# A change to a kernel

A Trainium2 kernel in Tile. Each change is traced through the code before it is run; then its result is given, and at the end why.

## The inputs

From the reference program:

~~~python
kernel_name = 'mk_prb_d2_jaxref_r8_0c3c84'
~~~

The reference program's inputs, by name, type and shape:

~~~text
L0_attn_x: float32 [8, 512, 128]
L0_attn_Q: float32 [64, 128, 16]
L0_attn_K: float32 [64, 128, 16]
L0_attn_V: float32 [64, 128, 16]
L0_attn_W: float32 [128, 64, 16]
L0_ffn_router_weight: float32 [32, 128]
L0_ffn_e_score_bias: float32 [32]
L0_ffn_gate_up_proj: float32 [32, 128, 128]
L0_ffn_down_proj: float32 [32, 128, 64]
L0_ffn_shared_gate_w: float32 [128, 128]
L0_ffn_shared_up_w: float32 [128, 128]
L0_ffn_shared_down_w: float32 [128, 128]
L1_attn_norm_w: float32 [128]
L1_attn_Wq: float32 [128, 128]
L1_attn_Wk: float32 [128, 64]
L1_attn_Wv: float32 [128, 64]
L1_attn_Wo: float32 [128, 128]
L1_attn_gate: float32 []
L1_attn_log_temperature: float32 []
L1_ffn_qweights: int32 [6, 128, 128]
L1_ffn_scales: float32 [6, 128, 8]
L1_ffn_biases: float32 [6, 128]
L1_ffn_lora_a: float32 [6, 32, 128]
L1_ffn_lora_b: float32 [6, 128, 32]
L1_ffn_ln_gamma: float32 [3, 128]
L1_ffn_ln_beta: float32 [3, 128]
~~~

## The kernel

This version passes the check below. Parts that the changes do not touch are left out, as marked.

~~~python
import math
from contextlib import ExitStack, contextmanager
import concourse.bass as bass
import concourse.tile as tile
from concourse import mybir
from concourse._compat import with_exitstack
from concourse.masks import make_causal_mask, make_identity
F32 = mybir.dt.float32
I32 = mybir.dt.int32
AF = mybir.ActivationFunctionType
ALU = mybir.AluOpType
AX = mybir.AxisListType
P = 128
B, L, D = 8, 512, 128
NT = L // P
TT = B * NT
LN_EPS = 1e-5
H0, DK0 = 16, 64
NPAIR = H0 // 2
# ... lines 20 to 22 left out
H1, KV1, DK1 = 4, 2, 32
RMS_EPS = 1e-6
L2_EPS2 = 1e-24
NBLK, GROUP, RANK = 3, 16, 32
MASKED = -1.0e30
HUGE = 3.0e38
@with_exitstack
def kernel_body(ctx: ExitStack, tc: tile.TileContext, a: dict, out: bass.AP):
    nc = tc.nc
    const = ctx.enter_context(tc.tile_pool(name="const", bufs=1))
    work = ctx.enter_context(tc.tile_pool(name="work", bufs=2))
    small = ctx.enter_context(tc.tile_pool(name="small", bufs=6))
    banks = {}
    @contextmanager
    def psum(**bufs):
        assert sum(bufs.values()) <= 8
        with tc.tile_pool(name="ps", bufs=1, space=bass.MemoryType.PSUM) as pool:
            outer, banks["pool"], banks["bufs"] = dict(banks), pool, bufs
            yield
            banks.clear()
            banks.update(outer)
    def bank(tag, name):
        return banks["pool"].tile([P, 512], F32, tag=tag, name=name, bufs=banks["bufs"][tag])
    def bank_a(name):
        return bank("a", name)
    def bank_b(name):
        return bank("b", name)
    def bank_c(name):
        return bank("c", name)
    x_b, x_in = [], a["x"].rearrange("b (t p) d -> b p t d", p=P)
    for b in range(B):
        t = const.tile([P, NT, D], F32, name=f"x_{b}", tag=f"x_{b}")
        nc.sync.dma_start(out=t, in_=x_in[b])
        x_b.append(t)
    def load(name, shape, src, dtype=F32, pool=const, eng=None):
# ... lines 58 to 64 stand in the diff
    wv = load("wv", [P, H0 * DK0], a["V"], pool=w0)
    wz = load("wz", [P, NPAIR, D], a["W"].rearrange("(c p) d -> p c d", p=P), pool=w0)
    wr = load("wr", [P, E], a["router"], pool=w0)
    ebias = load("ebias", [P, E], a["ebias"].partition_broadcast(P), pool=w0)
    wsgu = load("wsgu", [P, 2, P], a["shared_gu"], pool=w0)
    wsd = load("wsd", [P, D], a["shared_down"], pool=w0)
    norm_w = load("norm_w", [P, 1], a["norm_w"])
    wqkv_in = load("wqkv", [P, 256], a["wqkv"])
    wo = load("wo", [P, D], a["wo"])
    gate = load("gate", [P, 1], a["gate"].partition_broadcast(P))
    logt = load("logt", [P, 1], a["logt"].partition_broadcast(P))
    qw = load("qw", [P, 2 * NBLK, D], a["qweights"].rearrange("n o d -> o n d"), I32)
    qs = load("qs", [P, 2 * NBLK, D // GROUP], a["scales"].rearrange("n o g -> o n g"))
    la = load("la", [RANK, 2 * NBLK, D], a["lora_a"].rearrange("n r d -> r n d"))
    lbt = load("lbt", [RANK, 2 * NBLK, D], a["lora_b"].rearrange("n r o -> r n o"))
    bias_row = load("bias_row", [1, 2 * NBLK, D], a["biases"].unsqueeze(0))
    bias_col = load("bias_col", [P, 2 * NBLK], a["biases_t"])
    gamma = load("gamma", [P, NBLK], a["gamma"])
    beta = load("beta", [P, NBLK], a["beta"])
    ident = const.tile([P, P], F32, name="ident")
    make_identity(nc, ident)
    mask = const.tile([P, L], F32, name="mask")
    nc.gpsimd.memset(mask, 0.0)
# ... lines 88 to 95 stand in the diff
        if lower is None:
            nc.vector.tensor_scalar(t, src, scale, eps, ALU.mult, ALU.add)
        else:
            nc.vector.tensor_scalar(t, src, scale, lower, ALU.mult, ALU.max)
        nc.gpsimd.tensor_tensor(dst, t, neg_half[:, :n], ALU.pow)
    def ln_stats(rows):
        n = len(rows)
        mv = small.tile([P, n, 2], F32, name="mv", tag="mv")
        for t, r in enumerate(rows):
            st = small.tile([P, 6], F32, name="bn", tag="bn")
            nc.vector.bn_stats(st, r)
            nc.vector.bn_aggr(mv[:, t, :], st)
        rstd = small.tile([P, n], F32, name="rstd", tag="rstd")
        inv_sqrt(rstd, mv[:, :, 1], 1.0, LN_EPS)
        return mv, rstd
    def normalised(dst, src, mv, rstd, t):
        nc.vector.tensor_scalar(
            dst, src, mv[:, t, 0:1], rstd[:, t : t + 1], ALU.subtract, ALU.mult
        )
    def transposed(dst, src, copy):
        ps = bank_b("tp")
# ... lines 117 to 161 stand in the diff
    for b in range(B):
        mv, rstd = ln_stats([x_b[b][:, t, :] for t in range(NT)])
        xn = work.tile([P, NT, D], F32, name="xn", tag="xn", bufs=2)
        for t in range(NT):
            normalised(xn[:, t, :], x_b[b][:, t, :], mv, rstd, t)
        xt = w0.tile([P, L], F32, name=f"xnT_{b}", tag=f"xnT_{b}")
        transposed(xt, xn, nc.scalar.copy)
        xnT.append(xt)
    comb = w0.tile([P, TT, E], F32, name="comb")
    with tc.tile_pool(name="route", bufs=1) as rp:
        ex = rp.tile([P, TT, E], F32, name="ex")
        half = TT // 2
        for g in range(2):
            lg = bank_b("lg").rearrange("p (t e) -> p t e", e=E)
            for t in range(half):
                b, tb = divmod(g * half + t, NT)
                nc.tensor.matmul(
                    lg[:, t, :], lhsT=xnT[b][:, tb * P : (tb + 1) * P], rhs=wr,
                    start=True, stop=True,
                )
            mx = rp.tile([P, half], F32, name="mx", tag="mx", bufs=2)
            nc.vector.tensor_reduce(mx, lg, AX.X, ALU.max)
            nc.vector.tensor_tensor(
                ex[:, g * half : (g + 1) * half, :], lg,
                mx[:, :, None].to_broadcast([P, half, E]), ALU.subtract,
            )
        nc.scalar.activation(ex, ex, AF.Exp)
        rs = rp.tile([P, TT], F32, name="rs")
        nc.vector.tensor_reduce(rs, ex, AX.X, ALU.add)
        nc.vector.reciprocal(rs, rs)
        rw = rp.tile([P, TT, E], F32, name="rw")
        nc.vector.tensor_tensor(rw, ex, rs[:, :, None].to_broadcast([P, TT, E]), ALU.mult)
        cor = rp.tile([P, TT, E + 2], F32, name="cor")
        nc.gpsimd.memset(cor, NEG_PAD)
        nc.vector.tensor_tensor(
            cor[:, :, :E], rw, ebias[:, None, :].to_broadcast([P, TT, E]), ALU.add
# ... lines 198 to 206 left out
        nc.vector.tensor_tensor(rw, rw, ex, ALU.mult)
        ts = rp.tile([P, TT], F32, name="ts")
        nc.vector.tensor_reduce(ts, rw, AX.X, ALU.add)
        nc.vector.tensor_scalar_max(ts, ts, 1e-12)
        nc.vector.reciprocal(ts, ts)
        nc.vector.tensor_tensor(comb, rw, ts[:, :, None].to_broadcast([P, TT, E]), ALU.mult)
    stage.close()
    STEPS = ((3,), (2, 0), (1,))
    N0 = B * NPAIR
    load_of = {"dve": 0.0, "act": 0.0}
    def evacuate(dst, src, n, scale=None):
        dve, act = 0.16 + n * 1.04e-3, 0.2 + n * 0.75e-3
        if load_of["dve"] + dve <= load_of["act"] + act:
            load_of["dve"] += dve
            if scale is None:
                nc.vector.tensor_copy(dst, src)
            else:
                nc.vector.tensor_scalar_mul(dst, src, scale)
        else:
            load_of["act"] += act
            if scale is None:
                nc.scalar.copy(dst, src)
            else:
                nc.scalar.mul(dst, src, scale)
    sums = tc.tile_pool(name="sums", bufs=1, space=bass.MemoryType.DRAM)
    with (
        tc.tile_pool(name="att0", bufs=2) as ap,
        sums as dram,
        psum(s=3, t=2, y=1, m=2),
        tc.manual_schedule(),
    ):
        qk, vals, probs, pts, ssums, yts, scores = {}, {}, {}, {}, {}, {}, {}
        def project_qk(n, which):
            b, c = divmod(n, NPAIR)
            ps = bank("m", "qk_ps")
            w = (wq, wk)[which]
            nc.tensor.matmul(
                ps, lhsT=w[:, c * P : (c + 1) * P], rhs=xnT[b], start=True, stop=True
            )
            t = ap.tile([P, L], F32, name="qkT", tag=f"qkT{which}")
            evacuate(t, ps, L, None if which else 1.0 / D)
            qk[n, which] = t
        def project_v(b, g, t):
            if t == 0:
                vals[b, g] = ap.tile([P, NT, 512], F32, name="vs", tag="vs")
            ps = bank("m", "v_ps")
            nc.tensor.matmul(
                ps, lhsT=xnT[b][:, t * P : (t + 1) * P], rhs=wv[:, g * 512 : (g + 1) * 512],
                start=True, stop=True,
            )
            evacuate(vals[b, g][:, t, :], ps, 512)
        def spans(step):
            off = 0
            for i in STEPS[step]:
                yield i, off, (i + 1) * P
                off += (i + 1) * P
        def scores_of(n, step):
            qT, kT = qk[n, 0], qk[n, 1]
            sc = [bank("s", "sc") for _ in range(2)]
            for i, off, w in spans(step):
                for j in range(2):
                    r = slice(j * DK0, (j + 1) * DK0)
                    nc.tensor.matmul(
                        sc[j][:, off : off + w], lhsT=qT[r, i * P : (i + 1) * P],
                        rhs=kT[r, :w], start=True, stop=True,
                    )
            neg = ap.tile([P, 2, L], F32, name="neg", tag="neg")
            nmax = small.tile([P, 4], F32, name="nmax", tag="nmax")
            for k, (i, off, w) in enumerate(spans(step)):
                for j in range(2):
                    nc.vector.tensor_tensor_reduce(
                        out=neg[:, j, off : off + w], in0=sc[j][:, off : off + w],
                        in1=mask[:, L - w :], scale=-1.0, scalar=HUGE, op0=ALU.add,
                        op1=ALU.min, accum_out=nmax[:, 2 * k + j : 2 * k + j + 1],
                    )
                    load_of["dve"] += 0.24 + w * 1.06e-3
            scores[n, step] = neg, nmax
        def exponentials(n, step):
            b, c = divmod(n, NPAIR)
            if (c, step) == (0, 0):
                ssums[b] = ap.tile([P, 2, NPAIR, NT], F32, name="ssum", tag="ssum")
            neg, nmax = scores.pop((n, step))
            pr = ap.tile([P, 2, L], F32, name="pr", tag="pr")
            for k, (i, off, w) in enumerate(spans(step)):
                for j in range(2):
                    nc.scalar.activation(
                        pr[:, j, off : off + w], neg[:, j, off : off + w], AF.Exp,
                        bias=nmax[:, 2 * k + j : 2 * k + j + 1], scale=-1.0,
                        accum_out=ssums[b][:, j, c, i : i + 1],
                    )
                    load_of["act"] += 0.46 + w * 0.86e-3
            probs[n, step] = pr
        def transposes(n, step):
            if step == 0:
                pts[n] = ap.tile([P, 2, 4 * NT, P], F32, name="pT", tag="pT")
            pr, pt = probs.pop((n, step)), pts[n]
            blocks = 2 if step == 2 else 4
            first = STEPS[step][0]
            tp = [bank("t", "pt_ps") for _ in range(1 if step == 2 else 2)]
            for j in range(2):
                ps, at = (tp[0], j * 2) if step == 2 else (tp[j], 0)
                for k in range(blocks):
                    nc.tensor.transpose(
                        ps[:, (at + k) * P : (at + k + 1) * P], pr[:, j, k * P : (k + 1) * P],
                        ident,
                    )
                if step != 2:
                    evacuate(
                        pt[:, j, first :: NT, :], ps.rearrange("p (k q) -> p k q", q=P), 512
                    )
            if step == 2:
                evacuate(
                    pt[:, :, first : first + 2 * NT : NT, :],
                    tp[0].rearrange("p (j k q) -> p j k q", j=2, q=P), 512,
                )
        def values(n):
            b, c = divmod(n, NPAIR)
            pt, vs = pts.pop(n), vals[b, c // 4]
            y = bank("y", "yps")
            for k, lo, hi, i in ((0, 1, 4, 1), (0, 14, 15, 0), (1, 5, 8, 1), (2, 10, 12, 2), (3, 15, 16, 3)):
                for j in range(2):
                    h = (2 * c + j) % 8
                    nc.tensor.matmul(
                        y[j * DK0 : (j + 1) * DK0, i * P : (i + hi - lo) * P],
                        lhsT=vs[:, k, h * DK0 : (h + 1) * DK0],
                        rhs=pt[:, j, lo:hi, :].rearrange("p s q -> p (s q)"),
                        start=(lo == 1), stop=(k == NT - 1),
                    )
            yts[n] = ap.tile([P, L], F32, name="yT", tag="yT", bufs=12)
            evacuate(yts[n], y, L)
        def divisors(b):
            rinv = ap.tile([P, 2 * NPAIR * NT], F32, name="rinv", tag="rinv")
            nc.vector.reciprocal(rinv, ssums.pop(b).rearrange("p j c i -> p (j c i)"))
            ps = bank("m", "rT_ps")
            nc.tensor.transpose(ps[: 2 * NPAIR * NT, :P], rinv, ident)
            rT = ap.tile([2 * NPAIR * NT, P], F32, name="rT", tag="rT")
            nc.vector.tensor_copy(rT, ps[: 2 * NPAIR * NT, :P])
            rows = dram.tile([2, NPAIR * NT * P], F32, name=f"rows_{b}", tag=f"rows_{b}")
            nc.sync.dma_start(out=rows.rearrange("j (r q) -> (j r) q", q=P), in_=rT)
            rb = ap.tile([P, NPAIR, L], F32, name="rb", tag="rb", bufs=1)
# ... lines 347 to 351 left out
            for c in range(NPAIR):
                yt = yts[b * NPAIR + c]
                nc.gpsimd.tensor_tensor(yt, yt, rb[:, c, :], ALU.mult)
        def output(b):
            z = bank("m", "z").rearrange("p (t d) -> p t d", d=D)
            for t in range(NT):
                for c in range(NPAIR):
                    nc.tensor.matmul(
                        z[:, t, :], lhsT=yts[b * NPAIR + c][:, t * P : (t + 1) * P],
                        rhs=wz[:, c, :], start=(c == 0), stop=(c == NPAIR - 1),
                    )
            for c in range(NPAIR):
                del yts[b * NPAIR + c]
            nc.vector.scalar_tensor_tensor(x_b[b], z, 1.0 / H0, x_b[b], ALU.mult, ALU.add)
            load_of["dve"] += 0.75
        def other(tick):
            n, k = divmod(tick, 3)
            b, c = divmod(n, NPAIR)
# ... lines 370 to 374 left out
            elif b + 1 < B:
                project_v(b + 1, 0, c - 4)
            if b > 0 and (c, k) == (3, 0):
                output(b - 1)
# ... lines 379 to 382 left out
        scores_of(0, 0)
        for tick in range(3 * N0 + 3):
            if tick + 1 < 3 * N0:
                scores_of(*divmod(tick + 1, 3))
            if tick < 3 * N0:
                exponentials(*divmod(tick, 3))
            if 0 < tick <= 3 * N0:
                transposes(*divmod(tick - 1, 3))
            if tick < 3 * N0:
                other(tick)
            if tick >= 4 and (tick - 4) % 3 == 0:
                n = (tick - 4) // 3
                values(n)
# ... lines 396 to 407 stand in the diff
                acc = bank_c("acc")[:, :D]
                for g in range(4):
                    gs = slice(g * 512, (g + 1) * 512)
                    g_ps = bank_a("g_ps")
                    nc.tensor.matmul(g_ps, lhsT=tok, rhs=wgu[:, 0, gs], start=True, stop=True)
                    u_ps = bank_a("u_ps")
                    nc.tensor.matmul(u_ps, lhsT=tok, rhs=wgu[:, 1, gs], start=True, stop=True)
                    hm = mp.tile([P, 8, I_E], F32, name="hm", tag="hm")
                    hf = hm.rearrange("p e i -> p (e i)")
                    nc.scalar.activation(hf, g_ps, AF.Silu)
                    ce = comb[:, b * NT + t, g * 8 : (g + 1) * 8]
                    nc.gpsimd.tensor_tensor(
                        hm, hm, ce[:, :, None].to_broadcast([P, 8, I_E]), ALU.mult
                    )
                    nc.vector.tensor_tensor(hf, hf, u_ps, ALU.mult)
                    hT = mp.tile([P, 512], F32, name="hT", tag="hT")
                    transposed(
                        hT, hf.rearrange("p (c f) -> p c f", f=P),
                        nc.vector.tensor_copy if g % 2 else nc.scalar.copy,
                    )
                    for c in range(4):
                        nc.tensor.matmul(
                            acc, lhsT=hT[:, c * P : (c + 1) * P], rhs=wdn[:, 4 * g + c, :],
                            start=(g == 0 and c == 0), stop=False,
                        )
                s_ps = bank_a("s_ps")
                nc.tensor.matmul(
                    s_ps[:, :256], lhsT=tok, rhs=wsgu.rearrange("p k f -> p (k f)"),
                    start=True, stop=True,
                )
                sh = mp.tile([P, P], F32, name="sh", tag="sh")
                nc.scalar.activation(sh, s_ps[:, :P], AF.Silu)
                nc.vector.tensor_tensor(sh, sh, s_ps[:, P:256], ALU.mult)
                sT_ps = bank_b("sT_ps")
                nc.tensor.transpose(sT_ps[:, :P], sh, ident)
                sT = mp.tile([P, P], F32, name="sT", tag="sT")
# ... lines 444 to 591 stand in the diff
    from concourse.bass_utils import run_bass_kernel_spmd
    i = {k: np.asarray(v) for k, v in inputs.items()}
    gu = i["L0_ffn_gate_up_proj"].reshape(E, 2, I_E, D)
    laid = {
        "x": i["L0_attn_x"],
        "Q": i["L0_attn_Q"].transpose(1, 2, 0).reshape(D, -1),
        "K": i["L0_attn_K"].transpose(1, 2, 0).reshape(D, -1),
        "V": i["L0_attn_V"].transpose(1, 2, 0).reshape(D, -1),
        "W": i["L0_attn_W"].transpose(2, 1, 0).reshape(-1, D),
        "router": i["L0_ffn_router_weight"].T,
        "ebias": i["L0_ffn_e_score_bias"],
# ... lines 603 to 606 left out
        "norm_w": i["L1_attn_norm_w"].reshape(D, 1),
        "wqkv": np.concatenate([i["L1_attn_Wq"], i["L1_attn_Wk"], i["L1_attn_Wv"]], 1),
        "wo": i["L1_attn_Wo"],
        "gate": i["L1_attn_gate"].reshape(1),
        "logt": i["L1_attn_log_temperature"].reshape(1),
# ... lines 612 to 617 left out
        "gamma": i["L1_ffn_ln_gamma"].T,
        "beta": i["L1_ffn_ln_beta"].T,
# ... lines 620 to 622 left out
    for name, v in laid.items():
        v = np.ascontiguousarray(v)
        arrays[f"in_{name}"] = v
        args[name] = nc.dram_tensor(
            f"in_{name}", v.shape, mybir.dt.from_np(v.dtype), kind="ExternalInput"
        ).ap()
    out = nc.dram_tensor("out_0", (B, L, D), F32, kind="ExternalOutput").ap()
# ... lines 630 to 633 left out
~~~

## The check

Each version is built for the chip and then run in the instruction-level simulator with its race detector on. The run must end, and the outputs must be finite and agree with the reference within bounds. A version can fail by a data race, a semaphore race, a deadlock, NaN or inf, wrong values, a read of memory that it has not written, or a refusal by the build. The simulator fills memory that was never written with NaN and refuses most reads of bytes that still belong to an earlier tile. Tile gives a tile its slot at its first write; tiles of one tag take their slots in the order in which the code first writes them, while other ready work may be reordered; a deadlock over slots is found when the kernel is built.

## Change 1, to the kernel above

~~~diff
--- before.py
+++ after.py
@@ -58,7 +58,7 @@
         t = pool.tile(shape, dtype, name=f"{name}_sb", tag=f"{name}_sb", bufs=1)
         (eng or nc.scalar).dma_start(out=t, in_=src)
         return t
-    layer0 = ExitStack()
+    layer0, layer1 = ExitStack(), ExitStack()
     w0 = layer0.enter_context(tc.tile_pool(name="w0", bufs=1))
     wq = load("wq", [P, H0 * DK0], a["Q"], pool=w0)
     wk = load("wk", [P, H0 * DK0], a["K"], pool=w0)
@@ -88,8 +88,6 @@
     make_causal_mask(nc, mask[:, L - P :], MASKED)
     neg_half = const.tile([P, 32], F32, name="neg_half")
     nc.gpsimd.memset(neg_half, -0.5)
-    ones_row = const.tile([1, P], F32, name="ones_row")
-    nc.gpsimd.memset(ones_row, 1.0)
     def inv_sqrt(dst, src, scale, eps, lower=None):
         n = src.free_size()
         t = small.tile([P, n], F32, name="isq", tag="isq")
@@ -117,45 +115,6 @@
         for t in range(NT):
             nc.tensor.transpose(ps[:, t * P : (t + 1) * P], src[:, t, :], ident)
         copy(dst, ps)
-    def attention(heads, y, work):
-        nh, dv = len(heads), y.shape[2] // len(heads)
-        yps = bank_c("yps").rearrange("p (i j v) -> p i j v", i=NT, j=nh)
-        ssum = small.tile([P, NT, nh], F32, name="ssum", tag="ssum")
-        for i in range(NT):
-            n = (i + 1) * P
-            for j, (qT, kT, v) in enumerate(heads):
-                sc = bank_a("sc")
-                nc.tensor.matmul(
-                    sc[:, :n], lhsT=qT[:, i * P : n], rhs=kT[:, :n], start=True, stop=True
-                )
-                neg = work.tile([P, L], F32, name="neg", tag="neg")
-                nmax = small.tile([P, 1], F32, name="nmax", tag="nmax")
-                nc.vector.tensor_tensor_reduce(
-                    out=neg[:, :n], in0=sc[:, :n], in1=mask[:, L - n :], scale=-1.0,
-                    scalar=HUGE, op0=ALU.add, op1=ALU.min, accum_out=nmax,
-                )
-                pr = work.tile([P, L], F32, name="pr", tag="pr")
-                nc.scalar.activation(
-                    pr[:, :n], neg[:, :n], AF.Exp, bias=nmax, scale=-1.0,
-                    accum_out=ssum[:, i, j : j + 1],
-                )
-                pt_ps = bank_b("pt_ps")
-                for k in range(i + 1):
-                    ks = slice(k * P, (k + 1) * P)
-                    nc.tensor.transpose(pt_ps[:, ks], pr[:, ks], ident)
-                pt = work.tile([P, L], F32, name="pt", tag="pt")
-                nc.vector.tensor_copy(pt[:, :n], pt_ps[:, :n])
-                for k in range(i + 1):
-                    nc.tensor.matmul(
-                        yps[:, i, j, :], lhsT=pt[:, k * P : (k + 1) * P], rhs=v(k),
-                        start=(k == 0), stop=(k == i),
-                    )
-        rinv = small.tile([P, NT, nh], F32, name="rinv", tag="rinv")
-        nc.vector.reciprocal(rinv, ssum)
-        nc.vector.tensor_tensor(
-            y.rearrange("p i (j v) -> p i j v", j=nh), yps,
-            rinv[:, :, :, None].to_broadcast([P, NT, nh, dv]), ALU.mult,
-        )
     stage = ExitStack()
     stage.enter_context(psum(b=4))
     xnT = []
@@ -396,12 +355,129 @@
                 if n % NPAIR == NPAIR - 1:
                     divisors(n // NPAIR)
         output(B - 1)
-    with tc.tile_pool(name="moe", bufs=3) as mp, psum(a=4, b=2, c=2):
+    xnT1 = [None] * B
+    w1 = ctx.enter_context(tc.tile_pool(name="w1", bufs=1, side="right"))
+    pp = layer1.enter_context(tc.tile_pool(name="prep1", bufs=1, side="right"))
+    heads1, vals1, scores, probs, pts, ssums, yts = {}, {}, {}, {}, {}, {}, {}
+    nqk = H1 + KV1
+    def transposed1(src, name, pool, bufs=1):
+        ps = bank("m", "tp")
+        for t in range(NT):
+            nc.tensor.transpose(ps[:, t * P : (t + 1) * P], src[:, t, :], ident)
+        dst = pool.tile([P, L], F32, name=name, tag=name, bufs=bufs)
+        evacuate(dst, ps, L)
+        return dst
+    def prepared(b):
+        mv = small.tile([P, NT, 2], F32, name="mv1", tag="mv1")
+        for t in range(NT):
+            st = small.tile([P, 6], F32, name="bn", tag="bn")
+            nc.vector.bn_stats(st, x_b[b][:, t, :])
+            nc.vector.bn_aggr(mv[:, t, :], st)
+        load_of["dve"] += 1.8
+        rstd = small.tile([P, NT], F32, name="rstd1", tag="rstd1")
+        inv_sqrt(rstd, mv[:, :, 1], 1.0, LN_EPS)
+        yield
+        xn = pp.tile([P, NT, D], F32, name="xn1", tag="xn1", bufs=2)
+        nc.gpsimd.tensor_tensor(
+            xn, x_b[b], mv[:, :, 0:1].to_broadcast([P, NT, D]), ALU.subtract
+        )
+        nc.gpsimd.tensor_tensor(
+            xn, xn, rstd[:, :, None].to_broadcast([P, NT, D]), ALU.mult
+        )
+        ms = small.tile([P, NT], F32, name="ms", tag="ms")
+        nc.vector.tensor_tensor(ms, mv[:, :, 1], rstd, ALU.mult)
+        nc.vector.tensor_tensor(ms, ms, rstd, ALU.mult)
+        rms = small.tile([P, NT], F32, name="rms", tag="rms")
+        inv_sqrt(rms, ms, 1.0, RMS_EPS)
+        yield
+        xt = xnT1[b] = transposed1(xn, f"xnT1_{b}", w1)
+        nc.gpsimd.tensor_tensor(x_b[b], x_b[b], xn, ALU.add)
+        yield
+        qkv = pp.tile([P, NT, 256], F32, name="qkv", tag="qkv", bufs=4)
+        for t in range(0, NT, 2):
+            ps = bank("m", "qkv_ps").rearrange("p (t f) -> p t f", t=2)
+            for u in range(2):
+                nc.tensor.matmul(
+                    ps[:, u, :], lhsT=xt[:, (t + u) * P : (t + u + 1) * P], rhs=wqkv,
+                    start=True, stop=True,
+                )
+            nc.vector.tensor_tensor(
+                qkv[:, t : t + 2, :], ps,
+                rms[:, t : t + 2, None].to_broadcast([P, 2, 256]), ALU.mult,
+            )
+            load_of["dve"] += 0.69
+        vals1[b] = qkv
+        yield
+        sq = pp.tile([P, NT, nqk * DK1], F32, name="sqk", tag="sqk")
+        nc.gpsimd.tensor_tensor(
+            sq, qkv[:, :, : nqk * DK1], qkv[:, :, : nqk * DK1], ALU.mult
+        )
+        yield
+        s2 = small.tile([P, NT, nqk], F32, name="s2", tag="s2")
+        nc.vector.tensor_reduce(
+            s2, sq.rearrange("p t (h d) -> p t h d", d=DK1), AX.X, ALU.add
+        )
+        load_of["dve"] += 1.0
+        rn = small.tile([P, NT, nqk], F32, name="rn", tag="rn")
+        inv_sqrt(
+            rn.rearrange("p t h -> p (t h)"), s2.rearrange("p t h -> p (t h)"),
+            1.0, None, lower=L2_EPS2,
+        )
+        yield
+        qk = qkv[:, :, : nqk * DK1].rearrange("p t (h d) -> p t h d", d=DK1)
+        nc.vector.tensor_scalar_mul(rn[:, :, :H1], rn[:, :, :H1], tscale)
+        qn = pp.tile([P, NT, H1, DK1], F32, name="qn", tag="qn")
+        nc.gpsimd.tensor_tensor(
+            qn, qk[:, :, :H1], rn[:, :, :H1, None].to_broadcast([P, NT, H1, DK1]), ALU.mult
+        )
+        kn = pp.tile([P, NT, H1, DK1], F32, name="kn", tag="kn")
+        kr = kn.rearrange("p t (g r) d -> p t g r d", g=KV1)
+        for r in range(H1 // KV1):
+            nc.gpsimd.tensor_tensor(
+                kr[:, :, :, r, :], qk[:, :, H1:],
+                rn[:, :, H1:, None].to_broadcast([P, NT, KV1, DK1]), ALU.mult,
+            )
+        yield
+        heads1[b] = [
+            transposed1(t.rearrange("p t h d -> p t (h d)"), name, pp, 2)
+            for t, name in ((qn, "qT1"), (kn, "kT1"))
+        ]
+    PARTS = 8
+    with tc.tile_pool(name="moe", bufs=3) as mp, psum(a=4, b=2, c=1, m=1):
         wgu = load("wgu", [P, 2, E * I_E], a["gate_up"], pool=mp, eng=nc.sync)
         wdn = load(
             "wdn", [P, E // 2, D], a["down"].rearrange("(c p) d -> p c d", p=P), pool=mp,
             eng=nc.sync,
         )
+        wqkv = w1.tile([P, 256], F32, name="wqkv")
+        nc.vector.tensor_scalar_mul(wqkv, wqkv_in, norm_w)
+        tscale = w1.tile([P, 1], F32, name="tscale")
+        nc.scalar.activation(tscale, logt, AF.Exp)
+        row4 = w1.tile([P, NBLK, NT, D], F32, name="row4")
+        first_row = w1.tile([P, P], F32, name="first_row")
+        nc.gpsimd.memset(row4, 0.0)
+        nc.gpsimd.memset(first_row, 0.0)
+        nc.gpsimd.memset(first_row[:1], 1.0)
+        for n in range(NBLK):
+            nc.vector.tensor_copy(
+                row4[:1, n], bias_row[:, 2 * n, None, :].to_broadcast([1, NT, D])
+            )
+        wT = []
+        for n in range(2 * NBLK):
+            w = work.tile([P, D // GROUP, GROUP], F32, name="deq", tag="deq", bufs=2)
+            wf = w.rearrange("p g d -> p (g d)")
+            nc.vector.tensor_scalar(wf, qw[:, n, :], 1.0 / 7.5, -1.0, ALU.mult, ALU.add)
+            nc.vector.tensor_tensor(
+                w, w, qs[:, n, :, None].to_broadcast([P, D // GROUP, GROUP]), ALU.mult
+            )
+            lr = bank_b("lr")
+            nc.tensor.matmul(lr[:, :D], lhsT=lbt[:, n, :], rhs=la[:, n, :], start=True, stop=True)
+            nc.vector.tensor_tensor(wf, wf, lr[:, :D], ALU.add)
+            tp = bank_b("wt_ps")
+            nc.tensor.transpose(tp[:, :D], wf, ident)
+            wt = w1.tile([P, D], F32, name=f"wT_{n}", tag=f"wT_{n}")
+            nc.vector.tensor_copy(wt, tp[:, :D])
+            wT.append(wt)
         for b in range(B):
             for t in range(NT):
                 tok = xnT[b][:, t * P : (t + 1) * P]
@@ -444,148 +520,212 @@
                 nc.scalar.copy(sT, sT_ps[:, :P])
                 nc.tensor.matmul(acc, lhsT=sT, rhs=wsd, start=False, stop=True)
                 nc.vector.tensor_tensor(x_b[b][:, t, :], x_b[b][:, t, :], acc, ALU.add)
+            if b in (4, 6):
+                for _ in prepared(b // 2 - 2):
+                    pass
     layer0.close()
-    ctx.enter_context(psum(a=4, b=2, c=2))
-    w1 = ctx.enter_context(tc.tile_pool(name="w1", bufs=1))
-    wqkv = w1.tile([P, 256], F32, name="wqkv")
-    nc.vector.tensor_scalar_mul(wqkv, wqkv_in, norm_w)
-    tscale = w1.tile([P, 1], F32, name="tscale")
-    nc.scalar.activation(tscale, logt, AF.Exp)
-    row4 = w1.tile([1, NBLK, NT, D], F32, name="row4")
-    for n in range(NBLK):
-        nc.vector.tensor_copy(
-            row4[:, n], bias_row[:, 2 * n, None, :].to_broadcast([1, NT, D])
-        )
-    wT = []
-    for n in range(2 * NBLK):
-        w = work.tile([P, D // GROUP, GROUP], F32, name="deq", tag="deq", bufs=2)
-        wf = w.rearrange("p g d -> p (g d)")
-        nc.vector.tensor_scalar(wf, qw[:, n, :], 1.0 / 7.5, -1.0, ALU.mult, ALU.add)
-        nc.vector.tensor_tensor(
-            w, w, qs[:, n, :, None].to_broadcast([P, D // GROUP, GROUP]), ALU.mult
-        )
-        lr = bank_b("lr")
-        nc.tensor.matmul(lr[:, :D], lhsT=lbt[:, n, :], rhs=la[:, n, :], start=True, stop=True)
-        nc.vector.tensor_tensor(wf, wf, lr[:, :D], ALU.add)
-        tp = bank_b("wt_ps")
-        nc.tensor.transpose(tp[:, :D], wf, ident)
-        wt = w1.tile([P, D], F32, name=f"wT_{n}", tag=f"wT_{n}")
-        nc.vector.tensor_copy(wt, tp[:, :D])
-        wT.append(wt)
-    xnT = []
-    with tc.tile_pool(name="att1", bufs=2) as ap, tc.tile_pool(name="att1w", bufs=4) as aw:
-        for b in range(B):
-            mv, rstd = ln_stats([x_b[b][:, t, :] for t in range(NT)])
-            xn = work.tile([P, NT, D], F32, name="xn", tag="xn", bufs=2)
-            ss = small.tile([P, NT], F32, name="ss", tag="ss")
-            for t in range(NT):
-                normalised(xn[:, t, :], x_b[b][:, t, :], mv, rstd, t)
-                sq = work.tile([P, D], F32, name="sq", tag="sq")
-                nc.scalar.activation(sq, xn[:, t, :], AF.Square, accum_out=ss[:, t : t + 1])
-            rms = small.tile([P, NT], F32, name="rms", tag="rms")
-            inv_sqrt(rms, ss, 1.0 / D, RMS_EPS)
-            xt = w1.tile([P, L], F32, name=f"xnT1_{b}", tag=f"xnT1_{b}")
-            transposed(xt, xn, nc.scalar.copy)
-            xnT.append(xt)
-            nc.gpsimd.tensor_tensor(x_b[b], x_b[b], xn, ALU.add)
-            qkv = ap.tile([P, NT, 256], F32, name="qkv", tag="qkv")
-            for t in range(NT):
-                ps = bank_a("qkv_ps")
-                nc.tensor.matmul(
-                    ps[:, :256], lhsT=xt[:, t * P : (t + 1) * P], rhs=wqkv,
-                    start=True, stop=True,
-                )
-                nc.vector.tensor_scalar_mul(qkv[:, t, :], ps[:, :256], rms[:, t : t + 1])
-            nqk = H1 + KV1
-            qk = qkv[:, :, : nqk * DK1].rearrange("p t (h d) -> p t h d", d=DK1)
-            sq = work.tile([P, NT, nqk * DK1], F32, name="sqk", tag="sqk", bufs=2)
-            nc.gpsimd.tensor_tensor(
-                sq, qkv[:, :, : nqk * DK1], qkv[:, :, : nqk * DK1], ALU.mult
-            )
-            s2 = small.tile([P, NT, nqk], F32, name="s2", tag="s2")
-            nc.vector.tensor_reduce(
-                s2, sq.rearrange("p t (h d) -> p t h d", d=DK1), AX.X, ALU.add
-            )
-            rn = small.tile([P, NT, nqk], F32, name="rn", tag="rn")
-            inv_sqrt(
-                rn.rearrange("p t h -> p (t h)"), s2.rearrange("p t h -> p (t h)"),
-                1.0, None, lower=L2_EPS2,
-            )
-            nc.vector.tensor_scalar_mul(rn[:, :, :H1], rn[:, :, :H1], tscale)
-            qn = ap.tile([P, NT, H1, DK1], F32, name="qn", tag="qn")
-            nc.vector.tensor_tensor(
-                qn, qk[:, :, :H1], rn[:, :, :H1, None].to_broadcast([P, NT, H1, DK1]), ALU.mult
-            )
-            kn = ap.tile([P, NT, H1, DK1], F32, name="kn", tag="kn")
-            kr = kn.rearrange("p t (g r) d -> p t g r d", g=KV1)
-            for r in range(H1 // KV1):
-                nc.vector.tensor_tensor(
-                    kr[:, :, :, r, :], qk[:, :, H1:],
-                    rn[:, :, H1:, None].to_broadcast([P, NT, KV1, DK1]), ALU.mult,
-                )
-            qT = ap.tile([P, L], F32, name="qT1", tag="qT1")
-            transposed(qT, qn.rearrange("p t h d -> p t (h d)"), nc.scalar.copy)
-            kT = ap.tile([P, L], F32, name="kT1", tag="kT1")
-            transposed(kT, kn.rearrange("p t h d -> p t (h d)"), nc.scalar.copy)
-            heads = []
+    with (
+        tc.tile_pool(name="att1", bufs=2) as ap,
+        psum(s=4, t=2, m=2),
+        tc.manual_schedule(),
+    ):
+        def scores_of(b, step):
+            qT, kT = heads1[b]
+            sc = [bank("s", "sc") for _ in range(H1)]
+            for i, off, w in spans(step):
+                for h in range(H1):
+                    r = slice(h * DK1, (h + 1) * DK1)
+                    nc.tensor.matmul(
+                        sc[h][:, off : off + w], lhsT=qT[r, i * P : (i + 1) * P],
+                        rhs=kT[r, :w], start=True, stop=True,
+                    )
+            neg = ap.tile([P, H1, L], F32, name="neg", tag="neg")
+            nmax = small.tile([P, 2 * H1], F32, name="nmax", tag="nmax")
             for h in range(H1):
-                r = slice(h * DK1, (h + 1) * DK1)
-                c0 = (nqk + h * KV1 // H1) * DK1
-                heads.append(
-                    (qT[r, :], kT[r, :], lambda k, c0=c0, qkv=qkv: qkv[:, k, c0 : c0 + DK1])
-                )
-            y = ap.tile([P, NT, D], F32, name="y1", tag="y1")
-            attention(heads, y, aw)
+                for k, (i, off, w) in enumerate(spans(step)):
+                    nc.vector.tensor_tensor_reduce(
+                        out=neg[:, h, off : off + w], in0=sc[h][:, off : off + w],
+                        in1=mask[:, L - w :], scale=-1.0, scalar=HUGE, op0=ALU.add,
+                        op1=ALU.min, accum_out=nmax[:, H1 * k + h : H1 * k + h + 1],
+                    )
+                    load_of["dve"] += 0.24 + w * 1.06e-3
+            scores[b, step] = neg, nmax
+        def exponentials(b, step):
+            if step == 0:
+                ssums[b] = ap.tile([P, NT, H1], F32, name="ssum", tag="ssum")
+            neg, nmax = scores.pop((b, step))
+            pr = ap.tile([P, H1, L], F32, name="pr", tag="pr")
+            for h in range(H1):
+                for k, (i, off, w) in enumerate(spans(step)):
+                    nc.scalar.activation(
+                        pr[:, h, off : off + w], neg[:, h, off : off + w], AF.Exp,
+                        bias=nmax[:, H1 * k + h : H1 * k + h + 1], scale=-1.0,
+                        accum_out=ssums[b][:, i, h : h + 1],
+                    )
+                    load_of["act"] += 0.46 + w * 0.86e-3
+            probs[b, step] = pr
+        def transposes(b, step):
+            if step == 0:
+                pts[b] = ap.tile([P, H1, 4 * NT, P], F32, name="pT", tag="pT")
+            pr, pt = probs.pop((b, step)), pts[b]
+            blocks = 2 if step == 2 else 4
+            first = STEPS[step][0]
+            for h in range(0, H1, 4 // blocks):
+                ps = bank("t", "pt_ps")
+                for k in range(4):
+                    j, kt = divmod(k, blocks)
+                    nc.tensor.transpose(
+                        ps[:, k * P : (k + 1) * P], pr[:, h + j, kt * P : (kt + 1) * P], ident
+                    )
+                if step == 2:
+                    evacuate(
+                        pt[:, h : h + 2, first : first + 2 * NT : NT, :],
+                        ps.rearrange("p (j k q) -> p j k q", j=2, q=P), 512,
+                    )
+                else:
+                    evacuate(
+                        pt[:, h, first :: NT, :], ps.rearrange("p (k q) -> p k q", q=P), 512
+                    )
+        def values(b):
+            pt, qkv = pts.pop(b), vals1.pop(b)
+            rinv = small.tile([P, NT, H1], F32, name="rinv", tag="rinv")
+            nc.vector.reciprocal(rinv, ssums.pop(b))
+            wide = ap.tile([P, NT, H1, DK1], F32, name="wide", tag="wide", bufs=1)
+            nc.gpsimd.tensor_copy(wide, rinv[:, :, :, None].to_broadcast([P, NT, H1, DK1]))
+            y = bank("m", "y1_ps")
+            for k, lo, hi, i in ((0, 1, 4, 1), (0, 14, 15, 0), (1, 5, 8, 1), (2, 10, 12, 2), (3, 15, 16, 3)):
+                for h in range(H1):
+                    c0 = (nqk + h * KV1 // H1) * DK1
+                    nc.tensor.matmul(
+                        y[h * DK1 : (h + 1) * DK1, i * P : (i + hi - lo) * P],
+                        lhsT=qkv[:, k, c0 : c0 + DK1],
+                        rhs=pt[:, h, lo:hi, :].rearrange("p s q -> p (s q)"),
+                        start=(lo == 1), stop=(k == NT - 1),
+                    )
+            rT = transposed1(wide.rearrange("p t h d -> p t (h d)"), "rT1", ap)
             yT = ap.tile([P, L], F32, name="yT1", tag="yT1")
-            transposed(yT, y, nc.scalar.copy)
-            z = bank_c("z1").rearrange("p (t d) -> p t d", d=D)
+            nc.vector.tensor_tensor(yT, y, rT, ALU.mult)
+            load_of["dve"] += 0.69
+            yts[b] = yT
+        def output(b):
+            yT = yts.pop(b)
+            z = bank("m", "z1").rearrange("p (t d) -> p t d", d=D)
             for t in range(NT):
                 nc.tensor.matmul(
                     z[:, t, :], lhsT=yT[:, t * P : (t + 1) * P], rhs=wo, start=True, stop=True
                 )
             nc.vector.scalar_tensor_tensor(x_b[b], z, gate, x_b[b], ALU.mult, ALU.add)
+            load_of["dve"] += 0.75
+        slots = {}
+        for b in range(2, B):
+            for part in range(PARTS):
+                slots.setdefault(8 * b - 17 - b % 2 + 2 * part, []).append(b)
+        ahead = {b: prepared(b) for b in range(2, B)}
+        def advance(slot):
+            for b in slots.pop(slot, ()):
+                next(ahead[b], None)
+        advance(-1)
+        scores_of(0, 0)
+        for tick in range(3 * B + 3):
+            b, k = divmod(tick, 3)
+            slot = 8 * b + 3 * k
+            if tick + 1 < 3 * B:
+                scores_of(*divmod(tick + 1, 3))
+            advance(slot)
+            if tick < 3 * B:
+                exponentials(b, k)
+            if 0 < tick <= 3 * B:
+                transposes(*divmod(tick - 1, 3))
+            advance(slot + 1)
+            if b > 0 and k == 1:
+                values(b - 1)
+            if b > 0 and k == 2:
+                output(b - 1)
+            if k < 2:
+                advance(slot + 2)
+        assert not slots
+    layer1.close()
     out_t = out.rearrange("b (t p) d -> b p t d", p=P)
-    with tc.tile_pool(name="ffn1", bufs=3) as fp:
-        for b in range(B):
-            hT = xnT[b]
-            for n in range(NBLK):
-                y_ps = bank_a("y_ps")
-                yv = y_ps.rearrange("p (t d) -> p t d", d=D)
+    with (
+        tc.tile_pool(name="ffn1", bufs=3) as fp,
+        psum(y=3, t=3, o=2),
+        tc.manual_schedule(),
+    ):
+        hidden = dict(enumerate(xnT1))
+        state = {}
+        def linear(n, b):
+            y_ps = bank("y", "y_ps")
+            yv = y_ps.rearrange("p (t d) -> p t d", d=D)
+            nc.tensor.matmul(
+                y_ps, lhsT=first_row, rhs=row4[:, n].rearrange("p t d -> p (t d)"),
+                start=True, stop=False,
+            )
+            for t in range(NT):
                 nc.tensor.matmul(
-                    y_ps, lhsT=ones_row, rhs=row4[:, n].rearrange("p t d -> p (t d)"),
-                    start=True, stop=False,
+                    yv[:, t, :], lhsT=hidden[b][:, t * P : (t + 1) * P], rhs=wT[2 * n],
+                    start=False, stop=(t == NT - 1),
                 )
-                for t in range(NT):
-                    nc.tensor.matmul(
-                        yv[:, t, :], lhsT=hT[:, t * P : (t + 1) * P], rhs=wT[2 * n],
-                        start=False, stop=(t == NT - 1),
-                    )
-                mv, rstd = ln_stats([yv[:, t, :] for t in range(NT)])
-                yn = fp.tile([P, NT, D], F32, name="yn", tag="yn")
-                for t in range(NT):
+            mv, rstd = ln_stats([yv[:, t, :] for t in range(NT)])
+            nmr = small.tile([P, NT], F32, name="nmr", tag="nmr")
+            nc.vector.scalar_tensor_tensor(
+                nmr, mv[:, :, 0], -1.0, rstd, ALU.mult, ALU.mult
+            )
+            load_of["dve"] += 2.2
+            state[n, b] = yv, mv, rstd, nmr
+        def norm(n, b):
+            yv, mv, rstd, nmr = state[n, b]
+            yn = fp.tile([P, NT, D], F32, name="yn", tag="yn")
+            for t in range(NT):
+                if load_of["dve"] + 0.4 <= load_of["act"] + 0.5:
+                    load_of["dve"] += 0.4
                     normalised(yn[:, t, :], yv[:, t, :], mv, rstd, t)
-                gT = fp.tile([P, L], F32, name="gT", tag="gT")
-                transposed(
-                    gT, yn,
-                    lambda dst, ps, n=n: nc.scalar.activation(
-                        dst, ps, AF.Gelu, bias=beta[:, n : n + 1], scale=gamma[:, n : n + 1]
-                    ),
+                else:
+                    load_of["act"] += 0.5
+                    nc.scalar.activation(
+                        yn[:, t, :], yv[:, t, :], AF.Identity, bias=nmr[:, t : t + 1],
+                        scale=rstd[:, t : t + 1],
+                    )
+            state[n, b] = yn
+        def gelu(n, b):
+            yn = state[n, b]
+            ps = bank("t", "yn_ps")
+            for t in range(NT):
+                nc.tensor.transpose(ps[:, t * P : (t + 1) * P], yn[:, t, :], ident)
+            gT = fp.tile([P, L], F32, name="gT", tag="gT")
+            nc.scalar.activation(
+                gT, ps, AF.Gelu, bias=beta[:, n : n + 1], scale=gamma[:, n : n + 1]
+            )
+            load_of["act"] += 0.8
+            state[n, b] = gT
+        def summed(n, b):
+            o_ps = bank("o", "o_ps")
+            nc.tensor.matmul(o_ps, lhsT=wT[2 * n + 1], rhs=state.pop((n, b)), start=True, stop=True)
+            hN = fp.tile([P, L], F32, name="hN", tag="hN", bufs=B + 2)
+            nc.vector.scalar_tensor_tensor(
+                hN, o_ps, bias_col[:, 2 * n + 1 : 2 * n + 2], hidden[b], ALU.add, ALU.add
+            )
+            load_of["dve"] += 0.7
+            hidden[b] = hN
+        def stored(b):
+            ps = bank("t", "fin")
+            for t in range(NT):
+                nc.tensor.transpose(
+                    ps[:, t * P : (t + 1) * P], hidden[b][:, t * P : (t + 1) * P], ident
                 )
-                o_ps = bank_c("o_ps")
-                nc.tensor.matmul(o_ps, lhsT=wT[2 * n + 1], rhs=gT, start=True, stop=True)
-                hN = fp.tile([P, L], F32, name="hN", tag="hN")
-                nc.vector.scalar_tensor_tensor(
-                    hN, o_ps, bias_col[:, 2 * n + 1 : 2 * n + 2], hT, ALU.add, ALU.add
-                )
-                hT = hN
-            ps = bank_b("fin")
-            for t in range(NT):
-                nc.tensor.transpose(ps[:, t * P : (t + 1) * P], hT[:, t * P : (t + 1) * P], ident)
             o = fp.tile([P, NT, D], F32, name="o", tag="o")
             nc.vector.tensor_tensor(
                 o.rearrange("p t d -> p (t d)"), ps, x_b[b].rearrange("p t d -> p (t d)"), ALU.add
             )
+            load_of["dve"] += 0.7
             nc.sync.dma_start(out=out_t[b], in_=o)
+        items = [(n, b) for n in range(NBLK) for b in range(B)]
+        parts = (linear, norm, gelu, summed)
+        for tick in range(len(items) + 4):
+            for lag, part in enumerate(parts):
+                if 0 <= tick - lag < len(items):
+                    part(*items[tick - lag])
+            if 0 <= tick - 4 - 2 * B < B:
+                stored(tick - 4 - 2 * B)
 def kernel(**inputs):
     import numpy as np
     import concourse.bacc as bacc
~~~

### Trace

1. Hunks in order.
 - `layer0, layer1`: a second ExitStack.
 - `ones_row` goes; its one printed reader, `lhsT=ones_row`, goes too.
 - `attention` goes; its printed caller goes too.
 - New `w1` and `pp` on the right side, plus `transposed1` (PSUM tag m) and the generator `prepared(b)`.
 - MoE PSUM becomes a=4, b=2, c=1, m=1. The layer-1 weight preparation moves in, with `row4` widened to 128 partitions and a new `first_row`.
 - `prepared(0)` and `prepared(1)` run inside MoE.
 - Layer-1 attention becomes a manual pipeline with tags s=4, t=2, m=2.
 - The FFN becomes a manual pipeline with tags y=3, t=3, o=2.

2. Names. `prepared` reads `wqkv` and `tscale`, which are assigned below its definition. Its first run is at b=4 of the MoE loop, after `tscale = w1.tile(...)` and the `AF.Exp` write. `spans`, `STEPS` and `evacuate` are bound in the same function earlier. `scores`, `probs` and the rest are rebound before the new functions use them. Every `bank("m", ...)` call runs under a psum that holds m. Lines 198 to 206 and 347 to 351 are left out; no use of `ones_row` or `attention` is printed elsewhere.

3. Bias matmul. `row4` is zeroed whole, then `row4[:1, n]` receives the bias. `first_row` is zeroed, then its row 0 is set to 1. With K=128, the product is bias on every output row plus 127 zero terms. All bytes are written, so no NaN enters. The first matmul has `start=True` over all 512 columns and the four that follow accumulate. Value preserved.

4. `prepared` arithmetic. The old mean of xn² equals var·rstd², because xn has zero mean; `ms` is exactly mv[...,1]·rstd·rstd, and RMS_EPS is added afterwards. `x_b += xn` comes after the statistics and the subtraction. GpSimd operands are all SBUF, x_b, mv, rstd, qkv and rn among them. The PSUM qkv read is on DVE with one PSUM input. Two `start=True` matmuls share that bank at columns 0–255 and 256–511; each is complete alone, and clearing bits leaves data, as the Trainium skill's PSUM page says.

5. MoE with c=1, m=1. Can `acc` block? acc(t+1) needs acc(t) released, which needs `sT_ps` (tag b) and `s_ps` (tag a). Both precede every a and b tile of t+1 in first-write order, so acc(t) can always finish. Each m tile is filled and evacuated before the next. `prepared(b // 2 - 2)` gives 0 at b=4 and 1 at b=6, whose x_b sums are already in the code before them.

6. Generator slots. There are seven yields and so eight parts. Slots start at 8b-17-b%2: b=2 gives -1,1,…,13; b=3 gives 6,…,20; b=7 gives 38,…,52. The loop advances 8b, +1, +2 (k=0), +3, +4, +5 (k=1), +6, +7 (k=2), hence every integer to 8·8+7, plus -1 at the start. `assert not slots` holds.
 Are heads ready? `scores_of(b, 0)` is issued at tick 3b-1, just before slot 8b-2. The last part sits at 8b-3 (even) or 8b-4 (odd), so it comes earlier.

7. Buffer lifetimes in attention, program order.
 - qT1/kT1 with 2: b=2 writes at slot 13 (tick 4); batch 0's last score read was issued at tick 1.
 - qkv with 4: b is written near 8b-11; values(b-4) was issued near 8b-20. At most b-3 to b are live, four.
 - pT with 2: pts[b] begins at tick 3b+1, and values(b-1) reads in that same tick, so two live.
 - sqk and qn with 1: b=2 uses sqk at slots 7 and 9, b=3 at 14 and 16; no overlap.
 - m with 2: `y` stays live across one `transposed1`, two live; `z` and prepared tiles are single.
 - s with 4: the four `sc` are released by DVE reads issued before the next score call.
 No instruction needs a slot whose release stands later in the code.

8. Probability slots. Step 0 fills 3,7,11,15; step 1 fills 2,6,10,14, where 14 is i=0's only block (offset 384); step 2 fills 1 and 5. `values` reads 1–3, 14, 5–7, 10–11, 15: all written. Per head, `start` on columns 128–511 clears the bank in quadrant h; the later columns 0–127 overwrite because their bit is clear. Heads write partitions 0/32/64/96, so h=1 never clears h=0's bits, as the skill's zero region is bank × quadrant. Column tiles may share a bank, and a start at 96 is listed as legal on the TensorE page. Scores with row tiles 32h go to four separate banks.

9. Normalisation. `wide` is [p,t,h,d]; its transpose has row h·32+d and column t·128+p, the layout of `y`. `tensor_tensor(yT, y, rT)` has one PSUM input. The last trips b=8, k=1 and k=2 call values(7) and output(7).

10. FFN. Item 8n+b: summed(n,b) at tick 8n+b+3, linear(n+1,b) at 8n+b+8. hN with 10: nine live at most. stored(b) at tick 20+b, after summed(2,b) at 19+b; the last tick is 27, so b=7 is stored. Identity with scale rstd and bias -mean·rstd equals the DVE form. DVE and ACT may both read one y bank: Tile orders same-bank pairs of two engines within a tensor.

11. Space at the peak, layer-1 attention, in bytes per partition, rounding to 32.
 - const: 16384 + 1024 + 512 + 4·3072 + 192 + 6·32 + 512 + 2048 + 128 = 33280.
 - work: 4096 + 1024 = 5120.
 - small: printed tags 640 × 6 = 3840.
 - w1: 16384 + 6144 + 3072 + 1024 + 512 + 32 = 27168.
 - pp: 4096 + 16384 + 3072 + 2048 + 2048 + 4096 + 4096 = 35840.
 - att1: 16384 + 16384 + 65536 + 128 + 2048 + 2048 + 4096 = 106624.
 Sum 211872 against about 212,800: it fits by roughly 950. A left-out `small` tag could take some of that, but more than about 160 bytes per buffer would be needed. MoE sums to about 184000. Right-side pools close pp before w1, in stack order.

12. Weighing. No printed line gives a fault. What remains is the thin space margin, with the left-out lines unseen. The riskiest new access is the accumulation in `y` at four quadrants with a single `start` each, closed by `start=(lo == 1)` and disjoint 32-partition slices. The forecast is that the version passes, with a space refusal the likeliest alternative.

Verdict before the run: it passes the check (chance of passing: 82 in 100).

### Result

The version passed the check. It also gave the right result on a Trainium2 chip.

## Why change 1 passed

A near version deadlocked:

~~~text
DeadlockException: Deadlock detected!
Tile qkv_10354 (needed by I-10358, InstTensorTensor from kernel.py::404) is waiting for a slot of tag 'qkv' (without tag= or offset=, a tile's tag is its name) of pool 'prep1' (bufs=3); all of that tag's slots are held by qkv_10165, qkv_8864, qkv_9640.
Tile y1_ps_10367 (needed by I-10368, InstMatmult from kernel.py::599) is waiting for a slot of tag 'm' of pool 'ps' (bufs=2); all of that tag's slots are held by qkv_ps_10355, qkv_ps_10359.
If the tiles on a line above must be live at the same time, raise bufs= for their tag or give some of them another tag.
  line 770, in kernel: with tile.TileContext(nc) as tc:
~~~

From that version to this one:

~~~diff
--- before.py
+++ after.py
@@ -394,5 +394,5 @@
         nc.gpsimd.tensor_tensor(x_b[b], x_b[b], xn, ALU.add)
         yield
-        qkv = pp.tile([P, NT, 256], F32, name="qkv", tag="qkv", bufs=3)
+        qkv = pp.tile([P, NT, 256], F32, name="qkv", tag="qkv", bufs=4)
         for t in range(0, NT, 2):
             ps = bank("m", "qkv_ps").rearrange("p (t f) -> p t f", t=2)
@@ -591,5 +591,5 @@
             rinv = small.tile([P, NT, H1], F32, name="rinv", tag="rinv")
             nc.vector.reciprocal(rinv, ssums.pop(b))
-            wide = ap.tile([P, NT, H1, DK1], F32, name="wide", tag="wide")
+            wide = ap.tile([P, NT, H1, DK1], F32, name="wide", tag="wide", bufs=1)
             nc.gpsimd.tensor_copy(wide, rinv[:, :, :, None].to_broadcast([P, NT, H1, DK1]))
             y = bank("m", "y1_ps")
~~~

The tightest place is the `qkv` tag. `prepared(b)` first writes its tile in the fourth part, slot `8 * b - 17 - b % 2 + 6`. The last reader of batch b-3's tile is `values(b - 3)`, issued between slots 8b-12 and 8b-11.

For even b the write is at 8b-11, after that reader. For odd b it is at 8b-12, before it. So at b=3, in tick 4, `advance(slot + 1)` writes batch 3's `qkv` while batches 0, 1 and 2 still hold theirs, and `values(0)` comes later in that tick. Four tiles are live, and `bufs=4` holds them.

With `bufs=3` the message shows the cycle. `qkv_10354` waits while three tiles hold the slots (likely batches 0 to 2). Two `qkv_ps` tiles hold both `m` slots, their evacuation stuck behind the missing `qkv`. `y1_ps_10367`, likely of `values(0)`, then waits for `m`, yet `values(0)` is what would free a `qkv` slot. The rule comes from the message and from the stated first-write order.

The other hunk, `wide` with `bufs=1`, likely makes room. By the trace's sum, two `wide` buffers beside four `qkv` would need 213920 bytes against about 212,800 (not run). One suffices: `values` finishes reading `wide` within the same call.

The trace in hindsight. Step 7 decided it, with "At most b-3 to b are live, four": the near version's deadlock at three buffers agrees. It did not split odd from even b; for even b, `values(b - 3)` precedes the write, so three are live. Step 6 supplied the slot numbers.



Step 11 recounts to 211872 bytes, leaving roughly 950. It rested on unseen lines not adding a large `small` tag; the build accepted the space, which settles that doubt. The simulator pass settles the quadrant accumulation of step 8 for the checker, and the separate correct chip run shows a right result there for that run.

To carry over. When a software pipeline writes a tag's tile several ticks ahead, compare the exact call order inside the tick of each first write with that of the last reader of the tile it must replace, for odd and even trips separately, and count live tiles against `bufs`.
